# A change to a kernel

A Trainium2 kernel in raw Bass. Each change is traced through the code before it is run; then its result is given, and at the end why.

## The inputs

From the reference program:

~~~python
kernel_name = 'mk_conv_preact_d4_conv_nchw256_r4_29c0bb'
~~~

The reference program's inputs, by name, type and shape:

~~~text
x: float32 [16, 64, 16, 16]
L0_conv_od1_ca: float32 [16, 64]
L0_conv_od1_fs: float32 [64, 16]
L0_conv_od1_fc: float32 [64, 16]
L0_conv_od1_ff: float32 [64, 16]
L0_conv_od1_fw: float32 [64, 16]
L0_conv_od1_sp: float32 [1, 64, 3, 3]
L0_conv_od1_W: float32 [64, 64]
L0_conv_bn1_g: float32 [64]
L0_conv_bn1_b: float32 [64]
L0_conv_bn1_m: float32 [64]
L0_conv_bn1_v: float32 [64]
L0_conv_od2_ca: float32 [16, 64]
L0_conv_od2_fs: float32 [64, 16]
L0_conv_od2_fc: float32 [64, 16]
L0_conv_od2_ff: float32 [128, 16]
L0_conv_od2_fw: float32 [128, 16]
L0_conv_od2_sp: float32 [1, 64, 3, 3]
L0_conv_od2_W: float32 [128, 64]
L0_conv_bn2_g: float32 [128]
L0_conv_bn2_b: float32 [128]
L0_conv_bn2_m: float32 [128]
L0_conv_bn2_v: float32 [128]
L0_conv_proj_w: float32 [64, 128]
L0_conv_bn3_g: float32 [64]
L0_conv_bn3_b: float32 [64]
L0_conv_bn3_m: float32 [64]
L0_conv_bn3_v: float32 [64]
L0_conv_ca_w1: float32 [4, 64]
L0_conv_ca_w2: float32 [64, 4]
L0_conv_sa_w: float32 [1, 2, 7, 7]
L1_conv_Wk: float32 [64, 64]
L1_conv_bk: float32 [64]
L1_conv_Wq: float32 [64, 64]
L1_conv_bq: float32 [64]
L1_conv_Wv: float32 [64, 64]
L1_conv_bv: float32 [64]
L1_conv_Wr: float32 [64, 64]
L1_conv_br: float32 [64]
L1_conv_w_dw: float32 [64, 2]
L2_conv_W3: float32 [64, 64, 3, 3]
L2_conv_W1: float32 [64, 64]
L2_conv_b: float32 [64, 8]
L3_conv_w_qk: float32 [128, 64]
L3_conv_qk_g: float32 [128]
L3_conv_qk_b: float32 [128]
L3_conv_qk_m: float32 [128]
L3_conv_qk_v: float32 [128]
L3_conv_w_v: float32 [64, 64]
L3_conv_v_g: float32 [64]
L3_conv_v_b: float32 [64]
L3_conv_v_m: float32 [64]
L3_conv_v_v: float32 [64]
L3_conv_w_pe: float32 [64, 1, 5, 5]
L3_conv_pe_g: float32 [64]
L3_conv_pe_b: float32 [64]
L3_conv_pe_m: float32 [64]
L3_conv_pe_v: float32 [64]
L3_conv_w_proj: float32 [64, 64]
L3_conv_pr_g: float32 [64]
L3_conv_pr_b: float32 [64]
L3_conv_pr_m: float32 [64]
L3_conv_pr_v: float32 [64]
~~~

## The kernel

This version passes the check below. Parts that the changes do not touch are left out, as marked.

~~~python
from contextlib import ExitStack
import numpy as np
import concourse.bass as bass
from concourse import mybir
P = 128
C = 64
NB = 16
NP = NB // 2
W = 16
HW = W * W
CH = NP // 2
NK = HW // P
HEADS = 8
HD = C // HEADS
AREA = 4
AP_ = HW // AREA
NT = NP * AREA
MASKED = -1e30
# ... lines 19 to 25 stand in the diff
          ("Wk", 128), ("Wq", 128), ("Wv", 128), ("Wr", 128), ("bv_row", 128), ("bq_row", 128), ("w0_row", 128),
          ("w1_row", 128),
# ... lines 28 to 45 stand in the diff
def program(nc, x_in, const_in, shift_in, weight_in, param_in, out):
    F32 = mybir.dt.float32
    BF16 = mybir.dt.bfloat16
# ... lines 49 to 52 left out
    out_dram = out.rearrange("(t b) c h w -> (b c) t (h w)", b=2)
    const_at, const_n = places(CONST)
    weight_at, weight_n = places(WEIGHT)
    param_at, param_n = places(PARAM)
    with ExitStack() as ctx:
        def sb(name, cols, dt=F32):
            return ctx.enter_context(nc.sbuf_tensor(name, [P, cols], dt))[:, :]
        def sem(name):
            return ctx.enter_context(nc.semaphore(name))
        psum = ctx.enter_context(nc.psum_tensor("psum", [P, 8 * 512], F32))
        def bank(n, a=0, b=512):
            return psum[:, n * 512 + a:n * 512 + b]
        X = sb("X", NP * HW).rearrange("p (t n) -> p t n", t=NP)
        const = sb("const", const_n)
        weight = sb("weight", weight_n)
        param = sb("param", param_n)
        shift = sb("shift", NK * 324, BF16).rearrange("p (k y x) -> p k y x", k=NK, y=18)
        def cst(name):
            return const[:, const_at[name][0]:const_at[name][1]]
        def wt(name):
            return weight[:, weight_at[name][0]:weight_at[name][1]]
        def par(name):
            return param[:, param_at[name][0]:param_at[name][1]]
        ident = cst("ident")
        K7 = wt("K7").rearrange("p (k c n) -> p k c n", k=NK, c=2)
        lap = [None, cst("lap1").rearrange("p (k n) -> p k n", k=NK), cst("lap2").rearrange("p (k n) -> p k n", k=NK)]
# ... lines 79 to 85 stand in the diff
            small_bytes[0] += cols
# ... lines 87 to 93 stand in the diff
        gn_d, gn_d2, gn_ve, gn_rs, gn_nb = ([sm(NP) for _ in range(4)] for _ in range(5))
        xmean = sm(NP)
        ctx1, ctx2, gate1, gate2 = sm(NP), sm(NP), sm(4 * NP), sm(6 * NP)
        afw1, sa1, afw2, sa2 = sm(NP), sm(NP), sm(NB), sm(NB)
        hsum1, hsum3 = sm(NP), sm(NP)
        pooled = sm(2 * NP)
        mlp_r, mlp_s, cag = sm(2 * NP), sm(NP), sm(NP)
        sT = sm(2 * NK * NB).rearrange("p (c k i) -> p c k i", c=2, k=NK)
# ... lines 102 to 113 stand in the diff
            used[0] += cols
            assert used[0] <= AREA_COLS, used[0]
            return region[:, used[0] - cols:used[0]]
        FULL = NP * HW
        def pairs(cols=HW):
            return take(NP * cols).rearrange("p (t n) -> p t n", t=NP)
        used[0] = 0
        xn0, xs0, h1, hs1, h3, h4, x_add = (pairs() for _ in range(7))
        h2 = take(NB * HW).rearrange("p (t b n) -> p t b n", t=NP, b=2)
        wd1 = pairs(128)
        wd2 = pairs(128)
        wsps = [pairs(18) for _ in range(2)]
        taps_rest = [take(2 * NP * 18) for _ in range(2)]
        conv48 = [take(HW) for _ in range(2)]
        gate_map = [take(HW) for _ in range(3)]
        taps3 = [sb(f"taps3_{i}", 3 * 2 * NP * 18, BF16) for i in range(2)]
        used[0] = 0
        xn1 = pairs()
        xT = take(FULL).rearrange("p (k t c) -> p k t c", k=NK, t=NP)
        lT = [xT] + [take(FULL).rearrange("p (k t c) -> p k t c", k=NK, t=NP) for _ in range(2)]
        ek = pairs()
        ekT = take(FULL).rearrange("p (k t c) -> p k t c", k=NK, t=NP)
        vT = take(FULL).rearrange("p (t k c) -> p t k c", t=NP, k=NK)
        qT = take(FULL).rearrange("p (t k c) -> p t k c", t=NP, k=NK)
        q1 = xn1
        e_l = [pairs(), pairs(), ek]
        e_lT = [take(FULL).rearrange("p (k t c) -> p k t c", k=NK, t=NP) for _ in range(3)]
        att = take(NP * 384).rearrange("p (t s c) -> p t s c", t=NP, s=3)
        ctxT = pairs(128)
        mix = e_l[0][:, :, 0:128]
        mix2 = e_l[1][:, :, 0:128]
        wr_s = take(128)
# ... lines 146 to 168 stand in the diff
                 "sum2_mm map2_ready map2_mm hs1_ready y2_mm h2_ready y3_mm h3_ready pooled_ready mlp1_mm mlp1_ready "
                 "mlp2_mm cag_ready h4_ready h4T_mm sT_part sT_ready conv7_mm map3_ready map3_mm xadd_ready "
                 "k_mm kmax_ready kbias_ready ek_ready ekT_mm ekT_ready xT_mm xT_ready vT_mm vT_ready qT_mm ql_ready "
                 "qmax_ready qsub_ready qexp_ready qsum_ready qrec_ready qsm_ready q_mm q_ready "
                 "lT_mm lT_ready l_mm lmax_ready lbias_ready el_ready elT_mm elT_ready a_mm amask_ready ctxT_ready "
                 "amax_ready arec_ready att_ready cw_mm mix_step mix_ready y1out_mm rec1 "
                 "het_mm q3_mm q3_ready k3_mm k3_ready km_act km_dve km_pool v3_mm v3_ready twice_ready va_mm va_ready pe_mm acc_start acc_step "
# ... lines 176 to 182 stand in the diff
         sum2_mm, map2_ready, map2_mm, hs1_ready, y2_mm, h2_ready, y3_mm, h3_ready, pooled_ready, mlp1_mm, mlp1_ready,
         mlp2_mm, cag_ready, h4_ready, h4T_mm, sT_part, sT_ready, conv7_mm, map3_ready, map3_mm, xadd_ready,
         k_mm, kmax_ready, kbias_ready, ek_ready, ekT_mm, ekT_ready, xT_mm, xT_ready, vT_mm, vT_ready, qT_mm, ql_ready,
# ... lines 186 to 188 left out
         het_mm, q3_mm, q3_ready, k3_mm, k3_ready, km_act, km_dve, km_pool, v3_mm, v3_ready, twice_ready, va_mm, va_ready, pe_mm, acc_start, acc_step,
         s_mm, smax_ready, ssub_ready, e3_ready, e3T_mm, e3T_ready, o_mm, orec_ready, ob_ready, oT_mm, opp_ready,
         y3out_mm, xt_ready, yout_ready, dve_small, dve_gn) = (S[n] for n in names)
        x_ready = [sem(f"x{l}_ready") for l in range(1, 4)]
        gn_stat, gn_mv, gn_avg, gn_var, gn_pow, gn_coef, xn_ready = (
            sem(n)
            for n in ("gn_stat", "gn_mv", "gn_avg", "gn_var", "gn_pow", "gn_coef", "xn_ready"))
        ring = {"bulk": [0, 1, 2, 3, 4, 5], "small": [6, 7]}
        claimed = {"bulk": 0, "small": 0}
        reader = {}
        where = {}
        def claim(pe, key, sem_of_reader, value, kind="bulk"):
            n = ring[kind][claimed[kind] % len(ring[kind])]
            claimed[kind] += 1
            if n in reader:
                pe.wait_ge(*reader[n])
            reader[n] = (sem_of_reader, value)
            where[key] = n
            return n
        block = ctx.enter_context(nc.Block())
        @block.tensor
        def _(pe):
            mm, tr = nc.tensor.matmul, nc.tensor.transpose
            def group_means(l, g):
                pe.wait_ge(gn_mv, NP * l + 4 * (g + 1))
                n = claim(pe, ("gn", l, g), gn_coef, 2 * l + g + 1, "small")
                mm(bank(n, 0, 8), cst("pairavg"), mv[l][:, 4 * g:4 * g + 4, :].rearrange("p t s -> p (t s)"),
# ... lines 216 to 219 left out
            def gated_conv(i, src, src_ready, ctx_, ctx_src, ca, gates, n_gates, sems):
# ... lines 221 to 223 left out
                mm(bank(n, 0, NP)[0:32, :], wt(ca), ctx_src, start=True, stop=True).then_inc(ctx_mm_, 1)
# ... lines 225 to 242 left out
                for k in range(NK):
                    for tap in range(9):
                        dy, dx = tap // 3, tap % 3
# ... lines 246 to 280 left out
            def y2(t):
                pe.wait_ge(hs1_ready, t // 2 + 1)
                for b in range(2):
                    n = claim(pe, ("y2", t, b), h2_ready, 2 * t + b + 1)
                    half = slice(64 * b, 64 * b + 64)
                    mm(bank(n, 0, HW), wd2[half, t, :], hs1[half, t, :], start=True, stop=True).then_inc(y2_mm, 1)
# ... lines 287 to 298 left out
            pe.wait_ge(pooled_ready, CH + 1)
            n = claim(pe, "mlp1", mlp1_ready, 1, "small")
            mm(bank(n, 0, 2 * NP)[0:8, :], wt("caw1"), pooled, start=True, stop=True).then_inc(mlp1_mm, 1)
            pe.wait_ge(mlp1_ready, 2)
            n = claim(pe, "mlp2", cag_ready, 1, "small")
            mm(bank(n, 0, NP), wt("caw2")[0:8, :], mlp_s[0:8, :], start=True, stop=True).then_inc(mlp2_mm, 1)
# ... lines 305 to 394 left out
            def context_out(t):
                pe.wait_ge(ctxT_ready, t + 1)
                n = claim(pe, ("cw", t), mix_ready, t + 1, "small")
                mm(bank(n, 0, 128), ctxT[:, t, :], wr_s, start=True, stop=True).then_inc(cw_mm, 1)
# ... lines 399 to 406 left out
            def out1(t):
# ... lines 408 to 410 left out
                mm(bank(n, 0, HW), mix2[:, t, :], q1[:, t, :], start=True, stop=True).then_inc(y1out_mm, 1)
            for g in range(2):
                group_means(1, g)
            pe.wait_ge(row_ready, 1)
# ... lines 415 to 436 left out
            pe.wait_ge(hetw_ready, 1)
            for j in range(CH):
                pe.wait_ge(xn_ready, 2 * NP + 2 * j + 2)
                n = claim(pe, ("het", j), x_ready[2], 2 * j + 2)
                for tap in range(9):
                    dy, dx = tap // 3, tap % 3
                    last = mm(bank(n), W3[:, tap, :], xn_pad[:, 2 * j:2 * j + 2, dy:dy + W, dx:dx + W],
# ... lines 444 to 447 left out
            def block3_in(j):
                pe.wait_ge(xn_ready, 3 * NP + 2 * j + 2)
                xj = xn3[:, 2 * j:2 * j + 2, :].rearrange("p t n -> p (t n)")
                for key, w, mm_sem, ready, v in (("q3", "qW", q3_mm, q3_ready, 2 * j + 2),
                                                 ("k3", "kW", k3_mm, k3_ready, j + 1),
                                                 ("v3", "vW", v3_mm, v3_ready, j + 1)):
                    n = claim(pe, (key, j), ready, v)
                    mm(bank(n), wt(w), xj, start=True, stop=True).then_inc(mm_sem, 1)
            def block3_v(j):
                pe.wait_ge(v3_ready, j + 1)
                pe.wait_ge(twice_ready, 4 * (j + 1))
                for t in (2 * j, 2 * j + 1):
                    n = claim(pe, ("va", t), va_ready, 2 * t + 2)
                    for a in range(AREA):
# ... lines 462 to 473 stand in the diff
                    pe.wait_ge(q3_ready, 2 * j + 2)
                    pe.wait_ge(km_act, KM_ACT * (j + 1))
                    pe.wait_ge(km_dve, KM_DVE * (j + 1))
                n = claim(pe, ("s", u), ssub_ready, u + 1)
                mm(bank(n), qb[:, u, :, :].rearrange("p b n -> p (b n)"),
                   km[:, j % 2, u % 8, :, :].rearrange("p h m -> p (h m)"), start=True, stop=True).then_inc(s_mm, 1)
            def probs_T(u):
                pe.wait_ge(e3_ready, u + 1)
                n = claim(pe, ("e3T", u), e3T_ready, u + 1)
                for hp in range(HEADS // 2):
                    last = tr(bank(n, hp * 128, (hp + 1) * 128), e3[:, u % NE, hp * 128:(hp + 1) * 128], ident)
                last.then_inc(e3T_mm, 1)
            def values3(u):
                pe.wait_ge(e3T_ready, u + 1)
                if u % 4 == 0:
                    pe.wait_ge(va_ready, 2 * (u // 4) + 2)
                if u % 2 == 0:
                    claim(pe, ("o", u // 2), ob_ready, 2 * (u // 2) + 2)
                n = where[("o", u // 2)]
                dst = bank(n, (u % 2) * 256, (u % 2) * 256 + 144).rearrange("p (b h e) -> p b h e", b=2, h=HEADS)
                for hp in range(HEADS // 2):
                    last = mm(dst[:, :, 2 * hp:2 * hp + 2, :].rearrange("p b h e -> p b (h e)"),
                              e3T[:, u % NE, hp * 128:(hp + 1) * 128],
# ... lines 497 to 499 left out
            def back3(t):
                pe.wait_ge(ob_ready, 4 * t + 4)
                n = claim(pe, ("oT", t), opp_ready, t + 1)
                for a in range(AREA):
                    last = mm(bank(n, a * AP_, (a + 1) * AP_), ob[:, (4 * t + a) % 8, :, :].rearrange("p b c -> p (b c)"),
                              cst("fold"), start=True, stop=True)
                last.then_inc(oT_mm, 1)
            def out3(t):
                pe.wait_ge(opp_ready, t + 1)
# ... lines 509 to 524 stand in the diff
                    values3(u - 3)
                if u >= 8 and u % 4 == 0:
                    back3(u // 4 - 2)
# ... lines 528 to 530 left out
        def _(dve):
# ... lines 532 to 545 left out
            def gn_variance(l, g):
# ... lines 547 to 550 left out
                c = slice(4 * g, 4 * g + 4)
                step(v.tensor_tensor(gn_d[l][:, c], mv[l][:, c, 0], avg[:, :, 0], ALU.subtract))
                step(v.tensor_tensor(gn_d2[l][:, c], gn_d[l][:, c], gn_d[l][:, c], ALU.mult))
                v.scalar_tensor_tensor(out=gn_ve[l][:, c], in0=gn_d2[l][:, c], scalar=GN_EPS, in1=avg[:, :, 1],
                                       op0=ALU.add, op1=ALU.add).then_inc(gn_var, 1)
            def gn_coefs(l, g):
# ... lines 557 to 560 left out
                v.scalar_tensor_tensor(out=gn_nb[l][:, c], in0=avg[:, :, 0], scalar=-1.0, in1=gn_rs[l][:, c],
                                       op0=ALU.mult, op1=ALU.mult).then_inc(gn_coef, 1)
            def gn_apply(l, t, dst):
                dve.wait_ge(gn_coef, 2 * l + t // 4 + 1)
                src = X[:, t, :]
                if len(dst.shape) == 3:
                    src = src.rearrange("p (y x) -> p y x", y=W)
# ... lines 568 to 570 left out
            v.tensor_scalar(bn_ve, par("v"), 1e-5, None, ALU.add).then_inc(bn_ve_ready, 1)
# ... lines 572 to 577 left out
            for g in range(2):
                gn_coefs(0, g)
                c = slice(4 * g, 4 * g + 4)
                v.tensor_tensor(xmean[:, c], gn_d[0][:, c], gn_rs[0][:, c], ALU.mult).then_inc(xmean_ready, 1)
            for t in range(NP):
                gn_apply(0, t, xn0[:, t, :])
            dve.wait_ge(bn_pow_ready, 1)
            step(v.tensor_tensor(bn_s, par("g"), bn_ve, ALU.mult))
            step(v.tensor_tensor(bn_t, par("m"), bn_s, ALU.mult))
            v.tensor_tensor(bn_t, par("b"), bn_t, ALU.subtract).then_inc(bn_ready, 1)
            dve.wait_ge(bn_ready, 1)
            def gated(i, n_gates, xsrc, xdst, Wname, wsp, wd, sems, scale):
# ... lines 590 to 595 left out
                v.tensor_tensor(wsps[i], wt(wsp).unsqueeze(1).broadcast_to([P, NP, 18]),
                                gate[:, 0:NP].unsqueeze(2).broadcast_to([P, NP, 18]), ALU.mult).then_inc(dyn_ready_, 1)
# ... lines 598 to 616 left out
                for j in range(CH):
                    dve.wait_ge(map_mm_, j + 1)
                    v.tensor_tensor(xdst[:, 2 * j:2 * j + 2, :].rearrange("p t n -> p (t n)"),
                                    xsrc[:, 2 * j:2 * j + 2, :].rearrange("p t n -> p (t n)"),
                                    bank(where[("map", i, j)]), ALU.mult).then_inc(xs_ready_, 1)
# ... lines 622 to 625 left out
            v.tensor_tensor(w0br, par("w0"), par("br"), ALU.mult).then_inc(bias_ready, 1)
            v.tensor_reduce(hb_sum, par("hb"), X_AXIS, ALU.add).then_inc(bias_ready, 1)
            step(v.tensor_tensor(W3, W3, cst("het").unsqueeze(1).broadcast_to([P, 9, 128]), ALU.mult))
            step(v.tensor_scalar(cst("het"), cst("het"), -1.0, 1.0, ALU.mult, ALU.add))
            step(v.tensor_tensor(wt("Wc"), wt("Wc"), cst("het"), ALU.mult))
            v.tensor_tensor(W3[:, 4, :], W3[:, 4, :], wt("Wc"), ALU.add).then_inc(hetw_ready, 1)
# ... lines 632 to 638 left out
            v.tensor_scalar(pooled[:, 0:NP], hsum3, 1.0 / HW, None, ALU.mult).then_inc(pooled_ready, 1)
# ... lines 640 to 643 left out
            v.tensor_tensor(mlp_s[0:8, :], mlp_r[0:8, 0:NP], mlp_r[0:8, NP:2 * NP], ALU.add).then_inc(mlp1_ready, 1)
            dve.wait_ge(cag_ready, 1)
            for t in range(NP):
                v.tensor_scalar(h4[:, t, :], h3[:, t, :], cag[:, t:t + 1], None, ALU.mult).then_inc(h4_ready, 1)
            for j in range(CH):
                dve.wait_ge(h4T_mm, j + 1)
                src = bank(where[("h4T", j)]).rearrange("p (q k b c) -> p q k b c", q=2, k=NK, b=2)
# ... lines 651 to 655 left out
            dve.wait_ge(sT_part, 2 * CH)
            v.tensor_scalar(sT[:, 0, :, :], sT[:, 0, :, :], 1.0 / C, None, ALU.mult).then_inc(sT_ready, 1)
            for j in range(CH):
                dve.wait_ge(map3_mm, j + 1)
                c = slice(2 * j, 2 * j + 2)
                v.tensor_tensor(x_add[:, c, :].rearrange("p t n -> p (t n)"), h4[:, c, :].rearrange("p t n -> p (t n)"),
                                bank(where[("map", 2, j)]), ALU.mult).then_inc(xadd_ready, 1)
                dve.wait_ge(xadd_ready, j + 1)
                v.tensor_tensor(X[:, c, :], X[:, c, :], x_add[:, c, :], ALU.add).then_inc(x_ready[0], 1)
# ... lines 665 to 676 left out
            v.tensor_tensor(wr_s, wt("Wr"), wt("w0_row"), ALU.mult).then_inc(row_ready, 1)
            def keys_max(j):
# ... lines 679 to 681 left out
                step(v.tensor_scalar(kmax[:, c], kmax[:, c], par("bk"), None, ALU.add))
                v.tensor_scalar(kbias[:, c], kmax[:, c], -1.0, par("bk"), ALU.mult, ALU.add).then_inc(kbias_ready, 1)
            def level_max(j, s):
                c = slice(2 * j, 2 * j + 2)
                if s == 0:
                    src = xn1[:, c, :]
                    dve.wait_ge(xn_ready, 1 * NP + 2 * j + 2)
                else:
                    stepn = j * 2 + s - 1
                    dve.wait_ge(l_mm, stepn + 1)
                    src = bank(where[("l", stepn)]).rearrange("p (t n) -> p t n", t=2)
                step(v.tensor_reduce(lmax[s][:, c], src, X_AXIS, ALU.max))
                v.tensor_scalar(lbias[s][:, c], lmax[s][:, c], -1.0, None, ALU.mult).then_inc(lbias_ready, 1)
            def tokens(j):
                c = slice(2 * j, 2 * j + 2)
                for key, mm_sem, dst, row, ready in (("qT", qT_mm, qT, "bq_row", ql_ready), ("vT", vT_mm, vT, "bv_row", vT_ready)):
                    dve.wait_ge(mm_sem, j + 1)
                    v.tensor_tensor(dst[:, c, :, :].rearrange("p t k c -> p (t k) c"),
                                    bank(where[(key, j)]).rearrange("p (t c) -> p t c", t=4),
                                    wt(row).unsqueeze(1).broadcast_to([P, 4, 128]), ALU.add).then_inc(ready, 1)
# ... lines 702 to 716 left out
            def scores_in(t):
                dve.wait_ge(a_mm, t + 1)
                n = where[("a", t)]
                v.tensor_tensor(att[:, t, :, :], bank(n, 0, 384).rearrange("p (s c) -> p s c", s=3),
                                cst("apart").unsqueeze(1).broadcast_to([P, 3, 128]), ALU.add).then_inc(amask_ready, 1)
                v.tensor_tensor(ctxT[:, t, :], bank(n, 384, 512), cst("own"), ALU.mult).then_inc(ctxT_ready, 1)
# ... lines 723 to 726 left out
                v.scalar_tensor_tensor(out=abias[:, t, :], in0=amax[:, t, :], scalar=-1.0, in1=lrec[:, t, :],
                                       op0=ALU.mult, op1=ALU.mult).then_inc(arec_ready, 1)
            def mixing(t):
# ... lines 730 to 738 left out
                v.scalar_tensor_tensor(out=mix2[:, t, :], in0=bank(where[("cw", t)], 0, 128), scalar=krec[:, t:t + 1],
                                       in1=mix[:, t, :], op0=ALU.mult, op1=ALU.add).then_inc(mix_ready, 1)
            def add_out1(t):
                dve.wait_ge(y1out_mm, t + 1)
                v.scalar_tensor_tensor(out=X[:, t, :], in0=bank(where[("y1out", t)], 0, HW), scalar=w0br,
                                       in1=X[:, t, :], op0=ALU.add, op1=ALU.add).then_inc(x_ready[1], 1)
                gn_stats(2, t, x_ready[1], t + 1)
            dve.wait_ge(bias_ready, 2)
# ... lines 747 to 763 left out
            dve.wait_ge(zero_ready, 1)
            next_norm(2, lambda t: xn_pad[:, t, 1:17, 1:17])
            for j in range(CH):
                dve.wait_ge(het_mm, j + 1)
                n = where[("het", j)]
                for q in range(2):
                    t = 2 * j + q
                    v.scalar_tensor_tensor(out=X[:, t, :], in0=bank(n, q * HW, (q + 1) * HW), scalar=hb_sum,
                                           in1=X[:, t, :], op0=ALU.add, op1=ALU.add).then_inc(x_ready[2], 1)
                for t in (2 * j, 2 * j + 1):
                    gn_stats(3, t, x_ready[2], t + 1)
                if j % 2:
                    gn_aggr(3, j // 2)
            next_norm(3, lambda t: xn3[:, t, :])
            def masked_keys(j):
                dve.wait_ge(k3_ready, j + 1)
# ... lines 780 to 786 stand in the diff
                if t == 0:
                    dve.wait_ge(zero3_ready, 6)
                src = bank(where[("va", t)]).rearrange("p (a g h d) -> p a g h d", a=AREA, g=8, h=2)
                for hh in range(2):
# ... lines 791 to 817 stand in the diff
                v.tensor_tensor(s_sub[:, u % NE, :].rearrange("p (h m) -> p h m", h=HEADS), src,
                                smax[:, u, :].unsqueeze(2).broadcast_to([P, HEADS, AP_]), ALU.subtract)\
                    .then_inc(ssub_ready, 1)
            def normalise(w):
# ... lines 822 to 824 left out
                src = bank(where[("o", w)]).rearrange("p (t r) -> p t r", t=2)[:, :, 0:144]\
                    .rearrange("p t (b h e) -> p t b h e", b=2, h=HEADS)
                for b in range(2):
                    half = slice(64 * b, 64 * b + 64)
                    v.reciprocal(orec[half, 2 * w:2 * w + 2, :], src[half, :, b, :, 8]).then_inc(orec_ready, 1)
                for b in range(2):
                    half = slice(64 * b, 64 * b + 64)
                    dve.wait_ge(orec_ready, 2 * w + b + 1)
                    at = (2 * w) % 8
                    v.tensor_tensor(ob[half, at:at + 2, b, :].rearrange("p t (h d) -> p t h d", h=HEADS),
                                    src[half, :, b, :, 0:8],
                                    orec[half, 2 * w:2 * w + 2, :].unsqueeze(3).broadcast_to([64, 2, HEADS, HD]),
# ... lines 837 to 876 stand in the diff
                    add_pos(u // 4 - 2)
                if u >= 8 and u % 4 == 3:
                    add_out3(u // 4 - 2)
        @block.scalar
        def _(act):
            a = nc.scalar
            def gates(i, n_gates, gate, sems, tag):
# ... lines 884 to 889 left out
                a.activation(gate_map[i][0:NB, :], bank(where[("sum", i)], 0, HW)[0:NB, :], ACT.Sigmoid)\
# ... lines 891 to 907 left out
            def silu3(t):
                act.wait_ge(y3_mm, t + 1)
                a.activation(h3[:, t, :], bank(where[("y3", t)], 0, HW), ACT.Silu, scale=bn_s[:, BN3:BN3 + 1],
# ... lines 911 to 919 left out
            a.activation(gate_map[2][0:NB, :], bank(where["conv7"], 0, HW)[0:NB, :], ACT.Sigmoid).then_inc(map3_ready, 1)
# ... lines 921 to 931 left out
            def exp_level(j, s):
# ... lines 933 to 935 left out
                for q in range(2):
                    t = 2 * j + q
                    if s == 0:
                        src = xn1[:, t, :]
                    else:
                        src = bank(where[("l", j * 2 + s - 1)], q * HW, (q + 1) * HW)
# ... lines 942 to 983 left out
            def block3_qkv(j):
                act.wait_ge(q3_mm, j + 1)
                if j == 0:
                    act.wait_ge(zero3_ready, 6)
                src = bank(where[("q3", j)]).rearrange("p (t n) -> p t n", t=8)
                for b in range(2):
                    half = slice(64 * b, 64 * b + 64)
# ... lines 991 to 997 stand in the diff
                             bank(where[("v3", j)]).rearrange("p (t y x) -> p t y x", t=2, y=W), ACT.Identity,
                             scale=bn_s[:, BNV:BNV + 1], bias=bn_t[:, BNV:BNV + 1]).then_inc(v3_ready, 1)
                act.wait_ge(k3_ready, j + 1)
# ... lines 1001 to 1007 stand in the diff
                if u >= NE:
                    act.wait_ge(e3T_mm, u - NE + 1)
                a.activation(e3[:, u % NE, :], s_sub[:, u % NE, :], ACT.Exp, scale=HD ** -0.5).then_inc(e3_ready, 1)
# ... lines 1011 to 1015 left out
            def shifted_input(t):
                act.wait_ge(xn_ready, 3 * NP + t + 1)
                a.activation(X[:, t, :], X[:, t, :], ACT.Identity, bias=bn_t[:, BNPR:BNPR + 1]).then_inc(xt_ready, 1)
            block3_qkv(0)
# ... lines 1020 to 1026 stand in the diff
                if u >= 2:
                    probs_out(u - 2)
        @block.gpsimd
        def _(pool):
            g_ = nc.gpsimd
            g_.memset(half_neg, -0.5).then_inc(half_ready, 1)
            def gn_power(l):
                for g in range(2):
                    pool.wait_ge(gn_var, 2 * l + g + 1)
                    c = slice(4 * g, 4 * g + 4)
                    g_.tensor_tensor(gn_rs[l][:, c], gn_ve[l][:, c], half_neg[:, 0:4], ALU.pow).then_inc(gn_pow, 1)
            pool.wait_ge(half_ready, 1)
            gn_power(0)
            pool.wait_ge(bn_ve_ready, 1)
            g_.tensor_tensor(bn_ve, bn_ve, half_neg, ALU.pow).then_inc(bn_pow_ready, 1)
            g_.memset(xn_pad.rearrange("p t y x -> p (t y x)"), 0.0).then_inc(zero_ready, 1)
            g_.memset(v_pad.rearrange("p t y x -> p (t y x)"), 0.0).then_inc(zero3_ready, 1)
# ... lines 1044 to 1051 stand in the diff
            g_.memset(qb.rearrange("p t b n -> p (t b n)"), 0.0).then_inc(zero3_ready, 1)
            g_.memset(va.rearrange("p t b h e -> p (t b h e)"), 0.0).then_inc(zero3_ready, 1)
            g_.memset(ob.rearrange("p t b c -> p (t b c)"), 0.0).then_inc(zero3_ready, 1)
            for hh in range(2):
                pool.wait_ge(zero3_ready, 4 + hh)
                half = slice(64 * hh, 64 * hh + 64)
                ones = va[half, :, :, :, :].rearrange("p t b (g h) e -> p (t b g) h e", h=2)
                g_.memset(ones[:, :, hh, 8], 1.0).then_inc(zero3_ready, 1)
            pool.wait_ge(zero3_ready, 6)
            gn_power(3)
            for j in range(CH):
                pool.wait_ge(v3_ready, j + 1)
                if j:
                    pool.wait_ge(va_mm, 2 * j)
                for t in (2 * j, 2 * j + 1):
                    at = 4 * (t % 2)
                    for r in range(2):
                        g_.tensor_copy(v_twice[:, at:at + 4, r, :].rearrange("p t (y x) -> p t y x", y=4),
                                       v_pad[:, t, 2:18, 2:18].rearrange("p (t y) x -> p t y x", t=4))\
                            .then_inc(twice_ready, 1)
        @block.sync
        def _(sp):
            for j in range(CH):
                sp.dma_start(X[:, 2 * j:2 * j + 2, :], x_dram[:, 2 * j:2 * j + 2, :]).then_inc(x_loaded[j], 16)
                if j == 0:
                    sp.dma_start(param, param_in).then_inc(param_loaded, 16)
            sp.dma_start(const, const_in).then_inc(const_loaded, 16)
            cut = weight_at["K7"][0]
# ... lines 1080 to 1089 stand in the diff
    out[:k, :m] = w
    out[k:, m:] = w
    return out
def pack(table, parts):
    at, n = places(table)
    out = np.zeros((P, n), np.float32)
    for name, (a, b) in at.items():
        w = np.asarray(parts[name])
# ... lines 1098 to 1100 left out
def constants():
    i = np.arange(P)
    same_group = (i[:, None] // 2 == i[None] // 2) * 0.5
    own = (i[:, None] // C == i[None] // C) * 1.0
    y, x = np.divmod(np.arange(HW), W)
    def blur(ksize, sigma):
        a = np.arange(ksize, dtype=np.float64) - (ksize - 1) / 2.0
        g = np.exp(-a ** 2 / (2.0 * sigma ** 2))
        g = g / g.sum()
        k2 = (g[:, None] * g[None, :]).astype(np.float32).astype(np.float64)
        r = ksize // 2
        dy, dx = y[:, None] - y[None] + r, x[:, None] - x[None] + r
        inside = (dy >= 0) & (dy < ksize) & (dx >= 0) & (dx < ksize)
        return np.where(inside, k2[np.clip(dy, 0, ksize - 1), np.clip(dx, 0, ksize - 1)], 0.0)
    b1 = blur(3, 1.6)
    b2 = b1 @ blur(5, 1.6 * 2.0 ** (1.0 / 3.0))
    def chunks(m):
        return m.reshape(NK, P, -1).transpose(1, 0, 2).reshape(P, -1)
    het = ((i[:, None] % C) // (C // 8) - i[None] % C) % 2 == 0
    spread = np.zeros((NB, NP, P))
    for t in range(NP):
        for b in range(2):
            spread[2 * t + b, t, b * C:(b + 1) * C] = 1.0
    const = pack(CONST, {
# ... lines 1125 to 1131 stand in the diff
def layout(i):
    def col(a):
        return np.tile(np.asarray(a).reshape(-1, 1), (P // np.asarray(a).size, 1))
    def row(a):
        return np.broadcast_to(np.tile(np.asarray(a), 2), (P, P))
    o1, o2 = "L0_conv_od1_", "L0_conv_od2_"
    gates2 = [two(i[o2 + k].T) for k in ("fs", "fc")]
    for k in ("ff", "fw"):
        for b in range(2):
            g = np.zeros((32, P), np.float32)
            g[16 * b:16 * b + 16] = i[o2 + k].T
            gates2.append(g)
    y, x = np.divmod(np.arange(HW), W)
    ky, kx = y[:, None] - y[None] + 3, x[:, None] - x[None] + 3
    beyond = (ky < 0) | (ky > 6) | (kx < 0) | (kx > 6)
    k7 = i["L0_conv_sa_w"][0][:, np.clip(ky, 0, 6), np.clip(kx, 0, 6)].copy()
    k7[:, beyond] = 0.0
    k7 = k7.reshape(2, NK, P, HW).transpose(2, 1, 0, 3).reshape(P, -1)
    w3 = i["L2_conv_W3"]
    weight = pack(WEIGHT, {
        "ca1": two(i[o1 + "ca"].T), "gates1": np.concatenate([two(i[o1 + k].T) for k in ("fs", "fc", "ff", "fw")], 1),
        "sp1": two(i[o1 + "sp"][0].reshape(C, 9)), "W1": two(i[o1 + "W"].T),
        "ca2": two(i[o2 + "ca"].T), "gates2": np.concatenate(gates2, 1),
        "sp2": two(i[o2 + "sp"][0].reshape(C, 9)), "W2": np.tile(i[o2 + "W"].T, (2, 1)),
# ... lines 1156 to 1159 left out
        "W3": np.concatenate([two(w3[:, :, t // 3, t % 3].T) for t in range(9)], 1), "Wc": two(i["L2_conv_W1"].T),
        "qW": two(i["L3_conv_w_qk"][:C].T), "kW": two(i["L3_conv_w_qk"][C:].T), "vW": two(i["L3_conv_w_v"].T),
        "pW": two(i["L3_conv_w_proj"].T)})
# ... lines 1163 to 1173 stand in the diff
    from concourse.bass_utils import run_bass_kernel_spmd
    i = {k: np.asarray(a) for k, a in inputs.items()}
    const, shift = constants()
    weight, param = layout(i)
    arrays = {"x": np.ascontiguousarray(i["x"]), "const_in": const, "shift_in": shift, "weight_in": weight,
# ... lines 1179 to 1182 left out
    out = nc.dram_tensor("out", (NB, C, W, W), mybir.dt.float32, kind="ExternalOutput").ap()
# ... lines 1184 to 1186 left out
~~~

## The check

Each version is built for the chip and then run in the instruction-level simulator with its race detector on. The run must end, and the outputs must be finite and agree with the reference within bounds. A version can fail by a data race, a semaphore race, a deadlock, NaN or inf, wrong values, a read of memory that it has not written, or a refusal by the build. The simulator fills memory that was never written with NaN and refuses most reads of bytes that still belong to an earlier tile.

## Change 1, to the kernel above

~~~diff
--- before.py
+++ after.py
@@ -19,7 +19,7 @@
 BF16_ONE = 0x3F80
 GN_EPS = 1e-5
 CONST = [("ident", 128), ("pairavg", 128), ("own", 128), ("apart", 128), ("fold", 64), ("lap1", 2 * HW),
-         ("lap2", 2 * HW), ("headmask", HEADS), ("het", 128), ("spread", NP * 128), ("sumparts", NB)]
+         ("lap2", 2 * HW), ("headmask", HEADS), ("het", 128), ("spread", NP * 128), ("sumparts", NB), ("eye4", 32)]
 WEIGHT = [("ca1", 32), ("gates1", 4 * 128), ("sp1", 18), ("W1", 128),
           ("ca2", 32), ("gates2", 6 * 128), ("sp2", 18), ("W2", 128), ("proj", 64), ("caw1", 8), ("caw2", 128),
           ("K7", NK * 2 * HW),
@@ -28,18 +28,20 @@
           ("W3", 9 * 128), ("Wc", 128),
           ("qW", 128), ("kW", 128), ("vW", 128), ("pW", 128)]
 BN1, BN2, BN3, BNQ, BNK, BNV, BNPE, BNPR = range(8)
-NBN = 8
-PARAM = [("g", NBN), ("b", NBN), ("m", NBN), ("v", NBN), ("bk", 1), ("br", 1), ("w0", 1), ("hb", 8), ("pe", 25)]
+PE_HALF = 8
+NBN = 10
+PARAM = [("g", NBN), ("b", NBN), ("m", NBN), ("v", NBN), ("bk", 1), ("br", 1), ("w0", 1), ("hb", 8), ("pe", 25), ("pe4", 10)]
 def places(table):
     at, out = 0, {}
     for name, n in table:
         out[name] = (at, at + n)
         at += n
     return out, at
-PE_TAPS = 9
+PE_ROWS = 4
 KM_ACT = 3
 KM_DVE = HEADS - KM_ACT
-TAPS5 = [(dy, dx) for dy in range(5) for dx in range(5)]
+DVE_TAPS = [(dy, dx) for dy in range(PE_ROWS, 5) for dx in range(5)]
+ND = len(DVE_TAPS)
 def level_step(j, s):
     g, jj = divmod(j, 2)
     return 6 * g + (jj if s == 0 else 2 + 2 * jj + s - 1)
@@ -79,7 +81,7 @@
         W3 = wt("W3").rearrange("p (t o) -> p t o", t=9)
         xn_pad = sb("xn_pad", NP * 324).rearrange("p (t y x) -> p t y x", t=NP, y=18)
         v_pad = sb("v_pad", NP * 400).rearrange("p (t y x) -> p t y x", t=NP, y=20)
-        diag = sb("diag", PE_TAPS * 128).rearrange("p (t o) -> p t o", t=PE_TAPS)
+        w4 = sb("w4", 2 * 5 * 32).rearrange("p (h x o) -> p h x o", h=2, x=5)
         small_bytes = [0]
         small = sb("small", 1200)
         def sm(cols):
@@ -87,7 +89,7 @@
             assert small_bytes[0] <= 1200
             return small[:, small_bytes[0] - cols:small_bytes[0]]
         bn_s, bn_t, bn_ve = sm(NBN), sm(NBN), sm(NBN)
-        half_neg = sm(8)
+        half_neg = sm(NBN)
         w0br, hb_sum = sm(1), sm(1)
         stats = [sm(NP * 6).rearrange("p (t s) -> p t s", t=NP) for _ in range(4)]
         mv = [sm(NP * 2).rearrange("p (t s) -> p t s", t=NP) for _ in range(4)]
@@ -102,12 +104,12 @@
         kmax, kbias, ksum, krec = sm(NP), sm(NP), sm(NP), sm(NP)
         lmax, lbias = ([sm(NP) for _ in range(3)] for _ in range(2))
         lsum, lrec = (sm(3 * NP).rearrange("p (t s) -> p t s", t=NP) for _ in range(2))
-        pe_w = sm(25)
+        pe_w, pe4_w = sm(25), sm(10)
         amax, abias, asum, arec = (sm(3 * NP).rearrange("p (t s) -> p t s", t=NP) for _ in range(4))
         qmax, qsum, qrec = (sm(NP * NK * 2) for _ in range(3))
         smax = sb("smax", NT * HEADS).rearrange("p (t h) -> p t h", t=NT)
         orec = sb("orec", NT * HEADS).rearrange("p (t h) -> p t h", t=NT)
-        AREA_COLS = 32300
+        AREA_COLS = 33400
         region = sb("region", AREA_COLS)
         used = [0]
         def take(cols):
@@ -146,23 +148,24 @@
         used[0] = 0
         xn3 = pairs()
         qb = take(NT * 128).rearrange("p (t b n) -> p t b n", t=NT, b=2)
-        k3 = pairs()
+        k3 = take(2 * 512).rearrange("p (s n) -> p s n", s=2)
         km = take(2 * 8 * 512).rearrange("p (s t h m) -> p s t h m", s=2, t=8, h=HEADS)
         va = take(NT * 144).rearrange("p (t b h e) -> p t b h e", t=NT, b=2, h=HEADS, e=9)
         NE = 3
         s_sub = take(NE * 512).rearrange("p (r n) -> p r n", r=NE)
         e3 = take(NE * 512).rearrange("p (r n) -> p r n", r=NE)
         e3T = take(NE * 512).rearrange("p (r n) -> p r n", r=NE)
-        acc = pairs()
         ob = take(8 * 128).rearrange("p (t b c) -> p t b c", t=8, b=2)
-        opp = take(2 * HW).rearrange("p (r n) -> p r n", r=2)
-        yout = pairs()
+        acc, opp, yout = (xn_pad.rearrange("p t y x -> p (t y x)")[:, a * HW:b * HW].rearrange("p (s n) -> p s n", n=HW)
+                          for a, b in ((0, 4), (4, 6), (6, 10)))
+        v4 = take(2 * 4 * 2 * 320).rearrange("p (s c t y x) -> p s c t y x", s=2, c=4, t=2, y=16)
         v_twice = take(8 * 2 * AP_).rearrange("p (t r m) -> p t r m", t=8, r=2)
         x_loaded = [sem(f"x_loaded{j}") for j in range(CH)]
         const_loaded, param_loaded, w_early, w_late, shift_loaded = (
             sem(n) for n in ("const_loaded", "param_loaded", "w_early", "w_late", "shift_loaded"))
-        stored = sem("stored")
-        names = ("half_ready bn_ve_ready bn_pow_ready bias_ready bn_ready row_ready zero_ready zero3_ready diag_ready hetw_ready "
+        stored = [sem(f"stored{r}") for r in range(4)]
+        v4_ready = [sem(f"v4_ready{r}") for r in range(2)]
+        names = ("half_ready bn_ve_ready bn_pow_ready bias_ready bn_ready row_ready zero_ready zero3_ready diag_ready pe4_ready hetw_ready "
                  "xmean_ready ctx1_mm ctx1_ready gate1_mm gate1_ready dyn1_ready taps1_mm split1 split1_ready conv1_mm conv1_ready "
                  "sum1_mm map1_ready map1_mm xs0_ready y1_mm h1_ready "
                  "ctx2_mm ctx2_ready gate2_mm gate2_ready dyn2_ready taps2_mm split2 split2_ready conv2_mm conv2_ready "
@@ -176,7 +179,7 @@
                  "s_mm smax_ready ssub_ready e3_ready e3T_mm e3T_ready o_mm orec_ready ob_ready oT_mm opp_ready "
                  "y3out_mm xt_ready yout_ready dve_small dve_gn").split()
         S = {n: sem(n) for n in names}
-        (half_ready, bn_ve_ready, bn_pow_ready, bias_ready, bn_ready, row_ready, zero_ready, zero3_ready, diag_ready, hetw_ready,
+        (half_ready, bn_ve_ready, bn_pow_ready, bias_ready, bn_ready, row_ready, zero_ready, zero3_ready, diag_ready, pe4_ready, hetw_ready,
          xmean_ready, ctx1_mm, ctx1_ready, gate1_mm, gate1_ready, dyn1_ready, taps1_mm, split1, split1_ready, conv1_mm, conv1_ready,
          sum1_mm, map1_ready, map1_mm, xs0_ready, y1_mm, h1_ready,
          ctx2_mm, ctx2_ready, gate2_mm, gate2_ready, dyn2_ready, taps2_mm, split2, split2_ready, conv2_mm, conv2_ready,
@@ -462,12 +465,15 @@
                         last = tr(bank(n, a * 128, (a + 1) * 128), v_twice[:, (4 * t + a) % 8, :, :].rearrange("p r m -> p (r m)"),
                                   ident)
                     last.then_inc(va_mm, 1)
-                for t in (2 * j, 2 * j + 1):
-                    n = claim(pe, ("pe", t), acc_start, t + 1)
-                    for i, (dy, dx) in enumerate(TAPS5[:PE_TAPS]):
-                        last = mm(bank(n, 0, HW), diag[:, i, :], v_pad[:, t, dy:dy + W, dx:dx + W],
-                                  start=(i == 0), stop=(i == PE_TAPS - 1))
-                    last.then_inc(pe_mm, 1)
+            def block3_pos(j):
+                pe.wait_ge(v4_ready[j % 2], 16 * 16 * (j // 2 + 1))
+                n = claim(pe, ("pe", j), acc_start, 2 * j + 2)
+                for dx in range(5):
+                    for c in range(4):
+                        last = mm(bank(n)[32 * c:32 * c + 32, :], w4[:, c % 2, dx, :],
+                                  v4[:, j % 2, c, :, :, dx:dx + W], start=(dx == 0), stop=(dx == 4),
+                                  tile_position=(0, 32 * c))
+                last.then_inc(pe_mm, 1)
             def scores3(u):
                 j = u // 8
                 if u % 8 == 0:
@@ -509,16 +515,19 @@
                 n = claim(pe, ("y3out", t), yout_ready, t + 1)
                 mm(bank(n, 0, HW), wt("pW"), opp[:, t % 2, :], start=True, stop=True).then_inc(y3out_mm, 1)
             block3_in(0)
-            pe.wait_ge(diag_ready, PE_TAPS)
+            pe.wait_ge(diag_ready, 3)
             pe.wait_ge(zero3_ready, 6)
             block3_v(0)
+            block3_pos(0)
             for u in range(NT + 8):
                 if u < NT:
                     scores3(u)
-                if u % 8 == 3 and u // 8 + 1 < CH:
+                if u % 8 == 2 and u // 8 + 1 < CH:
                     block3_in(u // 8 + 1)
-                if u % 8 == 5 and u // 8 + 1 < CH:
+                if u % 8 == 4 and u // 8 + 1 < CH:
                     block3_v(u // 8 + 1)
+                if u % 8 == 6 and u // 8 + 1 < CH:
+                    block3_pos(u // 8 + 1)
                 if 2 <= u < NT + 2:
                     probs_T(u - 2)
                 if 3 <= u < NT + 3:
@@ -780,7 +789,7 @@
                 if j >= 2:
                     dve.wait_ge(s_mm, 8 * (j - 1))
                 for h in range(KM_ACT, HEADS):
-                    v.tensor_scalar(km[:, j % 2, :, h, :], k3[:, 2 * j:2 * j + 2, :].rearrange("p t (a m) -> p (t a) m", a=AREA),
+                    v.tensor_scalar(km[:, j % 2, :, h, :], k3[:, j % 2, :].rearrange("p (t m) -> p t m", t=8),
                                     cst("headmask")[:, h:h + 1], None, ALU.mult).then_inc(km_dve, 1)
             def values_in(t):
                 dve.wait_ge(va_mm, t + 1)
@@ -791,27 +800,29 @@
                     half = slice(64 * hh, 64 * hh + 64)
                     dst = va[half, 4 * t:4 * t + 4, :, :, :].rearrange("p t b (g h) e -> p t (b g) h e", h=2)
                     v.tensor_copy(dst[:, :, :, hh, 0:8], src[half, :, :, hh, :]).then_inc(va_ready, 1)
-            DVE_TAPS = TAPS5[PE_TAPS:]
-            ND = len(DVE_TAPS)
             def tap(t, i):
                 dy, dx = DVE_TAPS[i]
                 win = v_pad[:, t, dy:dy + W, dx:dx + W]
-                a = acc[:, t, :].rearrange("p (y x) -> p y x", y=W)
+                a = acc[:, t % 4, :].rearrange("p (y x) -> p y x", y=W)
                 if i == 0:
-                    dve.wait_ge(pe_mm, t + 1)
-                    prev, done_sem = bank(where[("pe", t)], 0, HW).rearrange("p (y x) -> p y x", y=W), acc_start
+                    dve.wait_ge(pe_mm, t // 2 + 1)
+                    q = t % 2
+                    prev = bank(where[("pe", t // 2)], q * HW, (q + 1) * HW).rearrange("p (y x) -> p y x", y=W)
+                    done_sem = acc_start
                 else:
                     if i == 1:
                         dve.wait_ge(acc_start, t + 1)
                     else:
-                        dve.wait_ge(acc_step, (ND - 1) * t + i - 1)
+                        dve.wait_ge(acc_step, (ND - 1) * 2 * (t // 2) + 2 * (i - 2) + t % 2 + 1)
                     prev, done_sem = a, acc_step
-                v.scalar_tensor_tensor(out=a, in0=win, scalar=pe_w[:, PE_TAPS + i:PE_TAPS + i + 1], in1=prev,
+                v.scalar_tensor_tensor(out=a, in0=win, scalar=pe_w[:, 5 * PE_ROWS + i:5 * PE_ROWS + i + 1], in1=prev,
                                        op0=ALU.mult, op1=ALU.add).then_inc(done_sem, 1)
-            def softmax_in(u):
+            def softmax_max(u):
                 dve.wait_ge(s_mm, u + 1)
                 src = bank(where[("s", u)]).rearrange("p (h m) -> p h m", h=HEADS)
                 v.tensor_reduce(smax[:, u, :], src, X_AXIS, ALU.max).then_inc(smax_ready, 1)
+            def softmax_in(u):
+                src = bank(where[("s", u)]).rearrange("p (h m) -> p h m", h=HEADS)
                 dve.wait_ge(smax_ready, u + 1)
                 if u >= NE:
                     dve.wait_ge(e3_ready, u - NE + 1)
@@ -837,40 +848,45 @@
                                     ALU.mult).then_inc(ob_ready, 1)
             def add_pos(t):
                 dve.wait_ge(oT_mm, t + 1)
-                dve.wait_ge(acc_step, (ND - 1) * (t + 1))
+                dve.wait_ge(acc_step, (ND - 1) * 2 * (t // 2 + 1) - 1 + t % 2)
                 if t >= 2:
                     dve.wait_ge(y3out_mm, t - 1)
                 v.scalar_tensor_tensor(out=opp[:, t % 2, :], in0=bank(where[("oT", t)], 0, HW), scalar=bn_t[:, BNPE:BNPE + 1],
-                                       in1=acc[:, t, :], op0=ALU.add, op1=ALU.add).then_inc(opp_ready, 1)
+                                       in1=acc[:, t % 4, :], op0=ALU.add, op1=ALU.add).then_inc(opp_ready, 1)
             def add_out3(t):
                 dve.wait_ge(y3out_mm, t + 1)
                 dve.wait_ge(xt_ready, t + 1)
-                v.scalar_tensor_tensor(out=yout[:, t, :], in0=bank(where[("y3out", t)], 0, HW),
+                if t >= 4:
+                    dve.wait_ge(stored[t % 4], 16 * (t // 4))
+                v.scalar_tensor_tensor(out=yout[:, t % 4, :], in0=bank(where[("y3out", t)], 0, HW),
                                        scalar=bn_s[:, BNPR:BNPR + 1], in1=X[:, t, :], op0=ALU.mult, op1=ALU.add)\
                     .then_inc(yout_ready, 1)
-            dve.wait_ge(diag_ready, PE_TAPS + 1)
+            dve.wait_ge(diag_ready, 3)
             masked_keys(0)
             for t in range(2):
                 values_in(t)
             for t in range(2):
                 tap(t, 0)
-            todo = [(t, i) for t in range(NP) for i in range(1, ND)]
+            todo = [(2 * j + q, i) for j in range(CH) for i in range(1, ND) for q in range(2)]
             done = 0
             for u in range(NT + 8):
-                if u % 8 == 6 and u // 8 + 1 < CH:
-                    j = u // 8 + 1
+                j = u // 8 + 1
+                if u % 8 == 5 and j < CH:
                     for t in (2 * j, 2 * j + 1):
                         values_in(t)
+                if u % 8 == 7 and j < CH:
                     for t in (2 * j, 2 * j + 1):
                         tap(t, 0)
                 if u < NT:
-                    softmax_in(u)
-                if u % 8 == 4 and u // 8 + 1 < CH:
-                    masked_keys(u // 8 + 1)
+                    softmax_max(u)
                 want = min(len(todo), (u + 1) * len(todo) // NT)
                 while done < want:
                     tap(*todo[done])
                     done += 1
+                if u < NT:
+                    softmax_in(u)
+                if u % 8 == 3 and j < CH:
+                    masked_keys(j)
                 if u >= 5 and u % 2 == 1 and (u - 5) // 2 < NT // 2:
                     normalise((u - 5) // 2)
                 if u >= 8 and u % 4 == 1:
@@ -991,7 +1007,7 @@
                     a.activation(qb[half, 8 * j:8 * j + 8, b, :], src[half, :, :], ACT.Identity,
                                  scale=bn_s[half, BNQ:BNQ + 1], bias=bn_t[half, BNQ:BNQ + 1]).then_inc(q3_ready, 1)
                 act.wait_ge(k3_mm, j + 1)
-                a.activation(k3[:, 2 * j:2 * j + 2, :].rearrange("p t n -> p (t n)"), bank(where[("k3", j)]), ACT.Identity,
+                a.activation(k3[:, j % 2, :], bank(where[("k3", j)]), ACT.Identity,
                              scale=bn_s[:, BNK:BNK + 1], bias=bn_t[:, BNK:BNK + 1]).then_inc(k3_ready, 1)
                 act.wait_ge(v3_mm, j + 1)
                 a.activation(v_pad[:, 2 * j:2 * j + 2, 2:18, 2:18],
@@ -1001,7 +1017,7 @@
                 if j >= 2:
                     act.wait_ge(s_mm, 8 * (j - 1))
                 for h in range(KM_ACT):
-                    a.activation(km[:, j % 2, :, h, :], k3[:, 2 * j:2 * j + 2, :].rearrange("p t (a m) -> p (t a) m", a=AREA),
+                    a.activation(km[:, j % 2, :, h, :], k3[:, j % 2, :].rearrange("p (t m) -> p t m", t=8),
                                  ACT.Copy, scale=cst("headmask")[:, h:h + 1]).then_inc(km_act, 1)
             def exp3(u):
                 act.wait_ge(ssub_ready, u + 1)
@@ -1020,7 +1036,7 @@
             for u in range(NT + 2):
                 if u < NT:
                     exp3(u)
-                if u % 8 == 4 and u // 8 + 1 < CH:
+                if u % 8 == 2 and u // 8 + 1 < CH:
                     block3_qkv(u // 8 + 1)
                 if u % 4 == 1 and u // 4 < NP:
                     shifted_input(u // 4)
@@ -1044,8 +1060,13 @@
             pool.wait_ge(bn_ready, 1)
             g_.tensor_scalar(pe_w, par("pe"), bn_s[:, BNPE:BNPE + 1], None, ALU.mult).then_inc(diag_ready, 1)
             pool.wait_ge(diag_ready, 1)
-            for i in range(PE_TAPS):
-                g_.tensor_scalar(diag[:, i, :], ident, pe_w[:, i:i + 1], None, ALU.mult).then_inc(diag_ready, 1)
+            for h in range(2):
+                c = slice(5 * h, 5 * h + 5)
+                g_.tensor_scalar(pe4_w[:, c], par("pe4")[:, c], bn_s[:, PE_HALF + h:PE_HALF + h + 1], None, ALU.mult)\
+                    .then_inc(pe4_ready, 1)
+                pool.wait_ge(pe4_ready, h + 1)
+                g_.tensor_tensor(w4[:, h, :, :], cst("eye4").unsqueeze(1).broadcast_to([P, 5, 32]),
+                                 pe4_w[:, c].unsqueeze(2).broadcast_to([P, 5, 32]), ALU.mult).then_inc(diag_ready, 1)
             gn_power(1)
             gn_power(2)
             pool.wait_ge(x_ready[1], NP)
@@ -1080,10 +1101,24 @@
             sp.dma_start(weight[:, 0:cut], weight_in[:, 0:cut]).then_inc(w_early, 16)
             sp.dma_start(shift.rearrange("p k y x -> p (k y x)"), shift_in.bitcast(BF16)).then_inc(shift_loaded, 16)
             sp.dma_start(weight[:, cut:weight_n], weight_in[:, cut:weight_n]).then_inc(w_late, 16)
+            def shifted_values(j):
+                sp.wait_ge(v3_ready, j + 1)
+                if j >= 2:
+                    sp.wait_ge(pe_mm, j - 1)
+                for c in range(4):
+                    for s in range(PE_ROWS):
+                        sp.dma_start(v4[32 * s:32 * s + 32, j % 2, c, :, :, :],
+                                     v_pad[32 * c:32 * c + 32, 2 * j:2 * j + 2, s:s + W, :]).then_inc(v4_ready[j % 2], 16)
+            sp.wait_ge(x_ready[1], NP)
+            shifted_values(0)
+            shifted_values(1)
             for t in range(NP):
+                if t % 2 == 1 and t // 2 + 2 < CH:
+                    shifted_values(t // 2 + 2)
                 sp.wait_ge(yout_ready, t + 1)
-                sp.dma_start(out_dram[:, t, :], yout[:, t, :]).then_inc(stored, 16)
-            sp.wait_ge(stored, 16 * NP)
+                sp.dma_start(out_dram[:, t, :], yout[:, t % 4, :]).then_inc(stored[t % 4], 16)
+            for r in range(4):
+                sp.wait_ge(stored[r], 16 * NP // 4)
 def two(w):
     k, m = w.shape
     out = np.zeros((2 * k, 2 * m), np.float32)
@@ -1125,7 +1160,7 @@
         "ident": np.eye(P), "pairavg": same_group, "own": own, "apart": (1.0 - own) * MASKED,
         "fold": np.concatenate([np.eye(64)] * 2), "lap1": chunks(np.eye(HW) - b1), "lap2": chunks(b1 - b2),
         "headmask": (i[:, None] % C // HD == np.arange(HEADS)[None]) * 1.0, "het": het * own,
-        "spread": spread.reshape(NB, -1), "sumparts": np.concatenate([np.eye(NB)] * 3)})
+        "spread": spread.reshape(NB, -1), "sumparts": np.concatenate([np.eye(NB)] * 3), "eye4": np.concatenate([np.eye(32)] * 4)})
     pad = np.zeros((HW, 18, 18))
     pad[np.arange(HW), y + 1, x + 1] = 1.0
     return const, chunks(pad.reshape(HW, -1) * BF16_ONE).astype(np.uint16)
@@ -1163,11 +1198,15 @@
     def norms(k):
         qk = i["L3_conv_qk_" + k]
         cols = [i[f"L0_conv_bn{n}_{k}"] for n in (1, 2, 3)] + [qk[:C], qk[C:]]
-        return np.concatenate([col(a) for a in cols + [i[f"L3_conv_{n}_{k}"] for n in ("v", "pe", "pr")]], 1)
+        cols += [i[f"L3_conv_{n}_{k}"] for n in ("v", "pe", "pr")]
+        pe = i["L3_conv_pe_" + k]
+        return np.concatenate([col(a) for a in cols + [pe[:32], pe[32:]]], 1)
+    pe4 = i["L3_conv_w_pe"].reshape(2, 32, 5, 5)[:, :, :PE_ROWS].transpose(2, 1, 0, 3).reshape(P, 10)
     param = pack(PARAM, {
         **{k: norms(k) for k in "gbmv"}, "bk": col(i["L1_conv_bk"]), "br": col(i["L1_conv_br"]),
         "w0": col(i["L1_conv_w_dw"][:, 0]), "hb": np.tile(i["L2_conv_b"], (2, 1)),
-        "pe": np.tile(i["L3_conv_w_pe"].reshape(C, 25), (2, 1))})
+        "pe": np.tile(i["L3_conv_w_pe"].reshape(C, 25), (2, 1)),
+        "pe4": pe4})
     return weight, param
 def kernel(**inputs):
     import concourse.bacc as bacc
~~~

### Trace

1. Hunks in order.
   - Tables: `eye4`, `pe4`, `NBN = 10`, `PE_ROWS = 4`, `DVE_TAPS` (5 taps).
   - SBUF: `diag` becomes `w4`, `half_neg` widens, `AREA_COLS` becomes 33400, `k3` becomes a 2-slot buffer. `acc`, `opp` and `yout` move onto `xn_pad`, and `v4` is new.
   - Semaphores: `stored[4]`, `v4_ready[2]`, `pe4_ready`.
   - PE: `block3_pos` replaces 9 diagonal taps per image, with one bank per pair. `block3_in` moves from u%8==3 to 2, `block3_v` from 5 to 4, and `block3_pos` runs at 6.
   - DVE: tap order, the `softmax_max`/`softmax_in` split, `values_in` at 5, `tap(t,0)` at 7, `masked_keys` at 3.
   - ACT: qkv at u%8==2.
   - Pool: builds `w4`.
   - SP: 16 shift DMAs per pair, and stores per ring slot.
   - Host: parameters.

2. Space. In fp32 columns: X 2048, const 2808, weight 5676, param 86, xn_pad 2592, v_pad 3200, w4 320, small 1200, smax 256, orec 256, region 33400. The sum is 51842, or 207368 B. Adding shift 1296 B and taps3 3456 B gives 212120 B, against about 208 KiB (the Trainium skill's SBUF page: 224 KiB less 16 KiB scratch). It fits by about 700 B. `small` adds up to about 1093 of 1200. The block 3 region takes 2048+4096+1024+8192+4608+4608+1024+5120+1024 = 31744 of 33400.

3. Is the overlay on `xn_pad` safe? 10·256 = 2560 of 2592 columns are used. PE last reads `xn_pad` in the het matmuls. DVE waits `het_mm` up to 4 before `next_norm(3)`, and all writes to acc/opp/yout come later on DVE. `acc` slot t%4: tap(4,0) runs at u=15 and add_pos(0) reads at u=9, both on DVE, with DVE's waits on its own `smax_ready` in between. `opp` keeps its `y3out_mm` wait. `yout` slot reuse waits `stored[t % 4]`, and each such semaphore has one store in flight. These close.

4. Are `v4`'s bytes written and ordered? For each j, 4 s × 4 c DMAs cover 4 partition blocks × 4 chunks × 2×16×20 elements, which is the whole slot. Rows s..s+15 lie within 20. Borders come from the memset that ACT awaits (`zero3_ready` 6) before `v3_ready`. The PE wait is 16·16·(j//2+1), the full count. Slot reuse at j=2 waits `pe_mm` 1, after the first 256 were consumed. Old region data: SP waits `x_ready[1]` = 8, after the attention block. This closes.

5. Is the tap matmul legal? `w4[:, c % 2, dx, :]` is 128×32, output is partitions 32c..32c+31 at column tile 32c, N = 2·16·16 = 512, one bank. Each chunk is its own quadrant, so four open groups with start at dx==0 are independent per the Trainium skill's PSUM page. Chunk c holds channels 32(c%2)..; `w4` rows 32s+i carry tap row s. DVE adds row 4 with index 20+i. The values agree.

6. `acc_step` counts: two images interleave, 8 steps per pair. Tap (t,2) waits 8(t//2)+0+t%2+1, which is the step of (t,1): 1 for q=0, 2 for q=1. add_pos waits 8(t//2+1)−1+t%2: 7 for t=0, 8 for t=1. Correct. At u, `want` = u+1, so pair j finishes at u = 8j+7; add_pos(0) comes at u=9. Fine.

7. Does SP stall PE? shifted_values(2) follows `yout_ready` 1, produced at DVE u=11; PE needs it at u=14. shifted_values(3) follows `yout_ready` 3 at DVE u=19; PE needs it at u=22. No cycle arises from this alone.

8. Do the moved claims keep the six-bank bulk ring free of cycles? A claim waits for the reader of the claim six earlier. From the start: q3,k3,v3,va0,va1,pe0 | s0,s1,s2,q3',k3',v3' | e0,s3,e1,o0,s4,va2 | va3,e2,s5,e3,o1,s6 | pe1,e4,s7,e5,o2,s8 | e6,oT0,...
   - v3' reuses pe0: `acc_start` 2 comes before the DVE loop.
   - e3 at PE u=5 reuses o0: `ob_ready` 2 from normalise(0) at DVE u=5. Its earlier waits include s_mm 6, already issued by scores3(5). It closes.
   - o2 at PE u=7 reuses o1: `ob_ready` 4 at DVE u=7, where s_mm 8 is already issued. It closes.
   - e6 at u=8 reuses pe1: `acc_start` 4 at DVE u=7. It closes.

9. Second pair. At PE u=9 values3(6) claims ("o", 3) with reader `(ob_ready, 2 * 3 + 2)` = 8. At PE u=10 the claims are s10, then the moved `block3_in(2)` (10%8==2) takes q3, k3, v3, then probs_T(8) takes e8. That is five claims after o3. values3(7) claims nothing. The sixth claim lands on o3's bank and waits `ob_ready` 8.
   The call to `out3` is among the left-out lines, so its u is unseen, but every placement gives a sixth claim no later than s11: y3out at u=10 makes it y3out; none there makes it s11 at the head of PE u=11; y3out at u=9 makes it e8.

10. Who raises `ob_ready` to 8? `normalise` increments twice per w, so 8 needs normalise(3), called at u=11 ((11−5)//2 = 3). On DVE at u=11 `softmax_max(11)` comes first, with `dve.wait_ge(s_mm, u + 1)` = 12. s_mm 12 comes from the matmul of scores3(11) on PE, which is behind the blocked claim in PE's program. PE waits for `ob_ready` 8, DVE waits for s_mm 12, and neither can advance.

11. Could the old schedule show this count is wrong? There `block3_in(2)` sat at u=11, after scores3(11). After o3 came s10, e8, at most y3out, then s11: at most the fourth claim. The k3 or v3 claim then hit o3's bank with s_mm 12 already issued, so DVE could reach normalise(3). The count agrees with a passing kernel; moving three claims ahead of s11 is what closes the cycle.

12. Weighing: the buffers, counts and operands of the new path hold as printed. The ring cycle at PE u=10/11 uses fixed program orders and counted waits, so it occurs on every schedule. The forecast is a deadlock in the second pair of block 3, before any output from the later images.

Verdict before the run: it deadlocks (chance of passing: 4 in 100).

### Result

The version deadlocked.

~~~text
DeadlockException: Deadlock detected!
simulate(): machine quiescent with 15 timeline(s) still parked — deadlock:
  Core 0: PE waits for DVE, DVE waits for PE.
  Core 0: PE is stuck at I-1034 (Matmult, kernel.py:516): ob_ready (Sem237) is 6 and must be >= 8. DVE I-2386 (TensorTensor, kernel.py:845) would add 1, but comes 12 instructions after I-2369, where DVE is stuck; 25 more instructions would add to it.
  Core 0: DVE is stuck at I-2369 (TensorReduce, kernel.py:823): s_mm (Sem229) is 11 and must be >= 12. PE I-1036 (Matmult, kernel.py:484) would add 1, but comes 1 instruction after I-1034, where PE is stuck; 20 more instructions would add to it.
  Core 0: SP is stuck at I-3308 (DMACopy, kernel.py:1119): yout_ready (Sem242) is 0 and must be >= 1. DVE I-2391 (TensorScalarPtr, kernel.py:861) would add 1, but comes 15 instructions after I-2369, where DVE is stuck; 7 more instructions would add to it.
  Core 0: ACT is stuck at I-3043 (EventSemaphore, just before kernel.py:1026): ssub_ready (Sem231) is 11 and must be >= 12. DVE I-2374 (TensorTensor, kernel.py:829) would add 1, but comes 3 instructions after I-2369, where DVE is stuck; 20 more instructions would add to it.
  Core 0: PL is stuck at I-3
~~~

## Trying a fix

Steps 9 and 10 found it: PE holds y3out at `ob_ready` 6, needing 8; DVE holds at `s_mm` 11, needing 12. At most four claims may separate an `o` claim from the score releasing it. `block3_v` at u=12 breaks this too; both calls need odd iterations.

~~~diff
--- before.py
+++ after.py
@@ -523,7 +523,7 @@
                 if u < NT:
                     scores3(u)
-                if u % 8 == 2 and u // 8 + 1 < CH:
+                if u % 8 == 1 and u // 8 + 1 < CH:
                     block3_in(u // 8 + 1)
-                if u % 8 == 4 and u // 8 + 1 < CH:
+                if u % 8 == 3 and u // 8 + 1 < CH:
                     block3_v(u // 8 + 1)
                 if u % 8 == 6 and u // 8 + 1 < CH:
~~~

After o3 come s10, e8, y3out, s11; after o4 come s12, e10, oT1, s13. The sixth claim therefore follows the releasing score. Projections precede ACT's use at u%8==2, and `va` transposes precede DVE's at 5. Recounting the remaining claims, with out3 likely at u%4==2, finds no cycle. Buffers and counts stay unchanged. The remaining risk is a race or wrong value in the later images, which the deadlock kept from running. Chance of passing: 83 in 100.

The patched version passed the check.

The run confirms that both moves together leave no cycle in the simulator; the patched version was not run on a chip. It cures the fault by changing claim order and gives up no part of the change, but `block3_v` now follows ACT's projections by one iteration instead of two. No run tested the `block3_v` move alone. "need odd iterations" holds for the printed bank split and order of calls; another split or order could also remove the cycle.

## Why change 1 failed

The rule comes from `claim`: a bulk claim waits for the reader of the claim six earlier, so that reader, and whatever stands before it on its engine, must not need anything PE issues behind the claim. The late place of `block3_in`, after the odd iteration's score, protected the old order. A chip would hang too (not run): the Trainium skill's page on debugging hangs lists an unsatisfiable set of semaphore waits as a cause.

The trace in hindsight. Steps 9 and 10 decided it and hold. Recounted from the code: 51842 columns, 212120 B, about 700 B spare, region 31744, and the claim list of step 8 agree. Step 9 rested on the left-out call of `out3` and covered its placements; the message shows the y3out branch, at PE u=10. The recount in the fix rests on the same left-out call. Step 8 listed the claims only as far as u=8, before the iteration u=10 that closes the cycle; step 9 took the count on from there.

To carry over. When claims on a rotating bank ring are moved, added or removed, recount which claim lands on each reader's bank, and check that nothing the reader's engine waits for up to that read is queued behind that claim.
